# A change to a kernel

A Trainium2 kernel in raw Bass. Each change is traced through the code before it is run; then its result is given, and at the end why.

## The inputs

From the reference program:

~~~python
kernel_name = 'mk_flamingo_gated_d2_seqx_r8_3d45a7'
~~~

The reference program's inputs, by name, type and shape:

~~~text
x: float32 [8, 128, 512]
ctx_4096: float32 [8, 128, 512]
mask_1x1xSxS2_ff0: float32 [1, 1, 128, 128]
g_xattn: float32 [2]
g_ffn: float32 [2]
L0_ffn_W_base: float32 [512, 512]
L0_ffn_b_base: float32 [512]
L0_ffn_W_gate: float32 [8, 512]
L0_ffn_A: float32 [8, 16, 512]
L0_ffn_B: float32 [8, 512, 16]
L1_xattn_Wq: float32 [4096, 512]
L1_xattn_Wk: float32 [1024, 512]
L1_xattn_Wv: float32 [1024, 512]
L1_xattn_Wo: float32 [512, 4096]
L1_xattn_q_norm_w: float32 [128]
L1_xattn_k_norm_w: float32 [128]
L1_ffn_lora_A: float32 [8, 16, 512]
L1_ffn_lora_B: float32 [8, 512, 16]
L1_ffn_W: float32 [512, 512]
L1_ffn_bias: float32 [512]
L1_ffn_lora_weights: float32 [8]
~~~

## The kernel

This version passes the check below. Parts that the changes do not touch are left out, as marked.

~~~python
from contextlib import ExitStack
import concourse.bass as bass
from concourse import mybir
F32 = mybir.dt.float32
F32R = mybir.dt.float32r
ALU = mybir.AluOpType
ACT = mybir.ActivationFunctionType
AX = mybir.AxisListType
P = 128
B = 8
D = 512
CH = D // P
G = 8
HG = 4
E = 8
R = 16
ER = E * R
TOPK = 9
NEG = -(2.0 ** 127)
LN_EPS = 1e-5
RMS_EPS = 1e-5
(K_FWD, K_FWD_SW, V_ODD, V_ODD_SW, W_ODD, C_INV1, C_INV2,
 E_INV1, E_INV2, O_INV1, O_INV2, HOLD, IDENT) = range(13)
N_DFT = 13
def need(eng, sem, value, hold=False):
    if isinstance(value, int) and value <= 0:
        return
    eng.wait_ge(sem, value)
    if hold and not isinstance(value, int):
        eng.nop(nofuse=True)
def cols(start, n):
    return slice(start, start + n) if isinstance(start, int) else bass.ds(start, n)
def flamingo_kernel(nc, x, ctx_n, ctx_t, mask, gates, dft_d, wbase_d, wag_d, bb_d, bcat_d,
                    wq_d, wkv_d, wo_d, qn_d, kn_d, lA_d, lB_d, lw_d, w1_d, b1_d, out):
    with ExitStack() as top:
        def sem(name):
            return top.enter_context(nc.semaphore(name))
        def sb(stack, name, shape, dt=F32):
            return stack.enter_context(nc.sbuf_tensor(name, shape, dt))
        bank = [top.enter_context(nc.psum_tensor(f"bank{i}", [P, 512], F32)) for i in range(8)]
# ... lines 41 to 53 left out
def phase_a(nc, sem, sb, bank, xres, nT_hi, nT_lo, cT_hi, cT_lo, gate, ident, neghalf,
            x, ctx_n, ctx_t, gates, dft_d, wbase_d, wag_d, bb_d, bcat_d):
    with ExitStack() as st:
# ... lines 57 to 154 left out
        PICK = 5
        ROUTE = 7
        def xb(b):
            return xres[:, cols(b * D, D)]
        def looped(eng, slot):
            slot(0, True, False)
            slot(1, True, True)
            with eng.Fori(2, B) as b:
                slot(b, True, True)
            slot(B, False, True)
        with nc.Block() as block:
            @block.sync
            def _(sp):
                sp.dma_start(xb(0), x[0]).then_inc(ld_x[0], 16)
                sp.dma_start(ctxn[:, 0:D], ctx_n[0]).then_inc(ld_c[0], 16)
                sp.dma_start(dft[:], dft_d[:]).then_inc(ld_dft, 16)
                sp.dma_start(xres[:, D:].rearrange("p (b d) -> p b d", d=D),
                             x[1:].rearrange("b p d -> p b d")).then_inc(ld_x[1], 16)
                sp.dma_start(ctxn[:, D:].rearrange("p (b d) -> p b d", d=D),
                             ctx_n[1:].rearrange("b p d -> p b d")).then_inc(ld_c[1], 16)
                sp.dma_start(ctxt[:], ctx_t[:]).then_inc(ld_ct, 16)
            @block.gpsimd
            def _(pool):
                pool.memset(neghalf[:], -0.5).then_inc(consts, 1)
                pool.memset(ninth[:], NEG).then_inc(consts, 1)
                pool.memset(lg[:], NEG).then_inc(consts, 1)
                pool.memset(two[:], NEG).then_inc(consts, 1)
                pool.wait_ge(consts, 4)
                def inverse_root(stats, root, mv, rstd, n):
                    need(pool, stats, 2 * n + 2, hold=True)
                    pool.tensor_scalar(mv[:, 1:2], mv[:, 1:2], LN_EPS, None, ALU.add).then_inc(root, 1)
                    need(pool, root, 2 * n + 1)
                    pool.tensor_tensor(rstd[:], mv[:, 1:2], neghalf[:, 0:1], ALU.pow).then_inc(root, 1)
                def slot(b, f, h):
                    if h:
                        inverse_root(h_stats, h_root, h_mv, h_rstd, b - 1)
                        need(pool, h_norm, b)
                        pool.tensor_tensor(xb(b - 1), xb(b - 1), bb[:], ALU.add).then_inc(h_bias, 1)
                        inverse_root(g_stats, g_root, g_mv, g_rstd, b - 1)
                    if f:
                        need(pool, picked, PICK * b + PICK)
                        need(pool, w_trans, b)
                        pool.tensor_tensor(wlagn[:], wlag[:],
                                           wrec[:].unsqueeze(2).broadcast_to([P, CH, P]),
                                           ALU.mult).then_inc(w_norm, 1)
                        if isinstance(b, int) and b == 0:
                            pool.wait_ge(ld_ct, 16)
                        here = cols(b * P, P)
                        pool.tensor_copy(cT_hi[:, :, here], ctxt[:, :, here]).then_inc(ct_hi, 1)
                        need(pool, ct_hi, b + 1)
                        pool.tensor_tensor(cT_lo[:, :, here], ctxt[:, :, here], cT_hi[:, :, here].bitcast(F32),
                                           ALU.subtract).then_inc(ct_lo, 1)
                inverse_root(f_stats, f_root, f_mv, f_rstd, 0)
                need(pool, bias_gated, 1)
                def slot_pool(b, f, h):
                    slot(b, f, h)
                    if f and not (isinstance(b, int) and b >= B - 1):
                        inverse_root(f_stats, f_root, f_mv, f_rstd, b + 1)
                slot_pool(0, True, False)
                slot_pool(1, True, True)
                with pool.Fori(2, B - 1) as b:
                    slot_pool(b, True, True)
                slot_pool(B - 1, True, True)
                slot_pool(B, False, True)
            @block.scalar
            def _(act):
                act.dma_start(gates_in[:], gates[:]).then_inc(ld_g, 16)
                act.dma_start(wbase[:], wbase_d[:]).then_inc(ld_w[0], 16)
                act.dma_start(wag[:], wag_d[:]).then_inc(ld_w[1], 16)
                act.dma_start(bcat[:], bcat_d[:]).then_inc(ld_w[2], 16)
                act.dma_start(bb[:], bb_d[:]).then_inc(ld_w[3], 16)
                act.wait_ge(ld_g, 16)
                act.activation(gate[:], gates_in[:], ACT.Tanh).then_inc(tanhed, 1)
                def slot(b, f, h):
                    if f:
                        for i in range(4):
                            need(act, k_fwd, 4 * b + i + 1)
                            if i == 0:
                                need(act, o_prod, 4 * b)
                            act.activation(kf[:, i, :], bank[1 + i][:], ACT.Copy).then_inc(k_copied, 1)
                    if h:
                        need(act, h_trans, b)
                        act.activation(n1T[:].rearrange("p c t -> p (c t)"), bank[5][:],
                                       ACT.Copy).then_inc(h_copied, 1)
                    if f:
                        need(act, corr, b + 1)
                        need(act, picked, PICK * b + 3)
                        for j in range(CH):
                            act.activation(elag[:, j, :], bank[1][:, j * P:(j + 1) * P], ACT.Exp,
                                           bias=ntop[:, j:j + 1]).then_inc(e_lag, 1)
                    if h:
                        need(act, h_step, ROUTE * (b - 1) + 3)
                        act.activation(eg[:], lg[:, 0:E], ACT.Exp, bias=nlg[:]).then_inc(h_exp, 1)
                        need(act, hw_trans, b)
                        act.activation(hwT[:], bank[5][:, 0:P], ACT.Copy).then_inc(hw_copied, 1)
                    if f:
                        need(act, w_trans, b + 1)
                        act.activation(wT[:], bank[2][:], ACT.Copy).then_inc(w_copied, 1)
                    if h:
                        need(act, g_trans, b)
                        act.activation(nT_hi[:, :, cols((b - 1) * P, P)],
                                       bank[5][:].rearrange("p (c t) -> p c t", c=CH),
                                       ACT.Copy).then_inc(g_hi, 1)
                looped(act, slot)
            @block.tensor
# ... lines 260 to 330 left out
            def _(dve):
                dve.wait_ge(tanhed, 1)
                dve.wait_ge(ld_w[3], 16)
                dve.tensor_scalar(bb[:], bb[:], gate[:, 1:2], None, ALU.mult).then_inc(bias_gated, 1)
                def statistics(src, stat, mv, done, n):
                    dve.bn_stats(stat[:], src).then_inc(done, 1)
                    need(dve, done, 2 * n + 1, hold=True)
                    dve.bn_aggr(mv[:], stat[:]).then_inc(done, 1)
                def normalise(dst, src, mv, rstd, root, done, n):
                    need(dve, root, 2 * n + 2)
                    dve.tensor_scalar(dst[:], src, mv[:, 0:1], rstd[:], ALU.subtract, ALU.mult).then_inc(done, 1)
                def pick_lags(b):
                    need(dve, corr, b + 1, hold=True)
                    for j in range(CH):
                        t = dve.max(top8[:, j, :], bank[1][:, j * P:(j + 1) * P])
                    t.then_inc(picked, 1)
                    need(dve, picked, PICK * b + 1)
                    dve.tensor_scalar(ntop[:], top8[:, :, 0], -1.0, None, ALU.mult).then_inc(picked, 1)
                    for j in range(CH):
                        t = dve.match_replace(rest8[:, j, :], top8[:, j, :], bank[1][:, j * P:(j + 1) * P], NEG)
                    t.then_inc(picked, 1)
                    need(dve, picked, PICK * b + 3, hold=True)
                    for j in range(CH):
                        t = dve.max(next8[:, j, :], rest8[:, j, :])
                    t.then_inc(lag9, 1)
                    need(dve, lag9, 3 * b + 1)
                    dve.tensor_copy(ninth[:, :, 0], next8[:, :, 0]).then_inc(lag9, 1)
                    need(dve, lag9, 3 * b + 2, hold=True)
                    for j in range(CH):
                        t = dve.match_replace(rest9[:, j, :], ninth[:, j, :], rest8[:, j, :], NEG)
# ... lines 361 to 364 left out
                    for j in range(CH):
                        t = dve.scalar_tensor_tensor(wlag[:, j, :], rest9[:, j, :], NEG, elag[:, j, :],
                                                     ALU.is_equal, ALU.mult, accum_out=wsum[:, j:j + 1])
                    t.then_inc(picked, 1)
                    need(dve, picked, PICK * b + 4)
                    dve.reciprocal(wrec[:], wsum[:]).then_inc(picked, 1)
                def route(b):
                    n = ROUTE * b
                    need(dve, h_low, b + 1)
                    dve.tensor_copy(lg[:, 0:E], bank[7][:, ER:ER + E]).then_inc(h_step, 1)
                    need(dve, h_step, n + 1, hold=True)
                    dve.max(lg8[:], lg[:, 0:E]).then_inc(h_step, 1)
                    need(dve, h_step, n + 2)
                    dve.tensor_scalar(nlg[:], lg8[:, 0:1], -1.0, None, ALU.mult).then_inc(h_step, 1)
                    dve.tensor_copy(two[:, 0:2], lg8[:, 0:2]).then_inc(h_step, 1)
                    need(dve, h_step, n + 4, hold=True)
                    dve.match_replace(lgr[:], two[:], lg[:], NEG).then_inc(h_step, 1)
                    need(dve, h_step, n + 5)
                    need(dve, h_exp, b + 1)
                    dve.scalar_tensor_tensor(rw[:], lgr[:, 0:E], NEG, eg[:], ALU.is_equal, ALU.mult,
                                             accum_out=rsum[:]).then_inc(h_step, 1)
                    need(dve, h_step, n + 6)
                    dve.reciprocal(rrec[:], rsum[:]).then_inc(routed, 1)
                    need(dve, routed, 2 * b + 1)
                    dve.tensor_scalar(rwn[:], rw[:], rrec[:], None, ALU.mult).then_inc(routed, 1)
                    need(dve, routed, 2 * b + 2)
                    dve.tensor_tensor(hw[:].rearrange("p (e r) -> p e r", e=E),
                                      bank[7][:, 0:ER].rearrange("p (e r) -> p e r", e=E),
                                      rwn[:].unsqueeze(2).broadcast_to([P, E, R]), ALU.mult).then_inc(h_step, 1)
                def slot(b, f, h, more):
                    if f:
                        need(dve, q_fwd, b + 1)
                        need(dve, corr, b)
                        need(dve, k_copied, 4 * b + 1)
                        dve.tensor_tensor(prod1[:], bank[0][:], kf[:, 0, :], ALU.mult).then_inc(c_prod, 1)
                        need(dve, k_copied, 4 * b + 2)
                        dve.tensor_tensor(prod2[:], bank[0][:], kf[:, 1, :], ALU.mult).then_inc(c_prod, 1)
                    if f:
                        pick_lags(b)
                    if h:
                        route(b - 1)
                        need(dve, h_out, b)
                        need(dve, h_bias, b)
                        dve.scalar_tensor_tensor(xb(b - 1), bank[6][:], gate[:, 1:2], xb(b - 1),
                                                 ALU.mult, ALU.add).then_inc(h_added, 1)
                        need(dve, h_added, b, hold=True)
                        statistics(xb(b - 1), g_stat, g_mv, g_stats, b - 1)
                    if f:
                        need(dve, w_fwd, 2 * b + 1)
                        dve.tensor_tensor(op[:, 0, :], bank[3][:], kf[:, 0, :], ALU.mult).then_inc(o_prod, 1)
                        dve.tensor_tensor(op[:, 1, :], bank[3][:], kf[:, 1, :], ALU.mult).then_inc(o_prod, 1)
                        need(dve, w_fwd, 2 * b + 2)
                        dve.tensor_tensor(op[:, 2, :], bank[4][:], kf[:, 2, :], ALU.mult).then_inc(o_prod, 1)
                        dve.tensor_tensor(op[:, 3, :], bank[4][:], kf[:, 3, :], ALU.mult).then_inc(o_prod, 1)
                    if h:
                        need(dve, g_trans, b - 1)
                        normalise(n2, xb(b - 1), g_mv, g_rstd, g_root, g_norm, b - 1)
                    if more:
                        statistics(xb(b + 1), f_stat, f_mv, f_stats, b + 1)
                    if f:
                        need(dve, f_out, b + 1)
                        dve.scalar_tensor_tensor(xb(b), bank[0][:], gate[:, 0:1], xb(b),
                                                 ALU.mult, ALU.add).then_inc(f_added, 1)
                        need(dve, f_added, b + 1, hold=True)
                        statistics(xb(b), h_stat, h_mv, h_stats, b)
                    if more:
                        normalise(nx, xb(b + 1), f_mv, f_rstd, f_root, f_norm, b + 1)
                    if f:
                        normalise(n1, xb(b), h_mv, h_rstd, h_root, h_norm, b)
                    if h:
                        need(dve, g_trans, b)
                        need(dve, g_hi, b)
                        dve.tensor_tensor(nT_lo[:, :, cols((b - 1) * P, P)],
                                          bank[5][:].rearrange("p (c t) -> p c t", c=CH),
                                          nT_hi[:, :, cols((b - 1) * P, P)].bitcast(F32),
                                          ALU.subtract).then_inc(g_lo, 1)
                dve.wait_ge(consts, 4)
                dve.wait_ge(ld_dft, 16)
                dve.tensor_copy(ident[:], dft[:, IDENT, :]).then_inc(bias_gated, 1)
                dve.wait_ge(ld_x[0], 16)
                statistics(xb(0), f_stat, f_mv, f_stats, 0)
                normalise(nx, xb(0), f_mv, f_rstd, f_root, f_norm, 0)
                dve.wait_ge(ld_x[1], 16)
                slot(0, True, False, True)
                slot(1, True, True, True)
                with dve.Fori(2, B - 1) as b:
                    slot(b, True, True, True)
                slot(B - 1, True, True, False)
                slot(B, False, True, False)
def phase_c(nc, sem, sb, bank, xres, nT_hi, nT_lo, cT_hi, cT_lo, gate, ident, neghalf,
            mask, wq_d, wkv_d, wo_d, qn_d, kn_d):
    LAG = 4
    N = G * B
    with ExitStack() as st:
        qT_hi = sb(st, "qT_hi", [P, HG, B * P], F32R)
        qT_lo = sb(st, "qT_lo", [P, HG, B * P], F32R)
        kT_hi = sb(st, "kT_hi", [P, B * P], F32R)
        kT_lo = sb(st, "kT_lo", [P, B * P], F32R)
        v_hi = sb(st, "v_hi", [P, B * P], F32R)
        v_lo = sb(st, "v_lo", [P, B * P], F32R)
        wq_raw = sb(st, "wq_raw", [P, HG, CH * P])
        wq_hi = sb(st, "wq_hi", [P, HG, CH * P], F32R)
        wq_lo = sb(st, "wq_lo", [P, HG, CH * P], F32R)
        wo_raw = sb(st, "wo_raw", [P, HG, D])
        wo_hi = sb(st, "wo_hi", [P, HG, D], F32R)
        wo_lo = sb(st, "wo_lo", [P, HG, D], F32R)
        wkv_raw = sb(st, "wkv_raw", [P, CH * 2 * P])
        wkv_hi = sb(st, "wkv_hi", [P, CH * 2 * P], F32R)
        wkv_lo = sb(st, "wkv_lo", [P, CH * 2 * P], F32R)
        score = sb(st, "score", [P, HG, P])
        prob = sb(st, "prob", [P, HG, P])
        probn = sb(st, "probn", [P, HG, P])
        pT_hi = sb(st, "pT_hi", [P, HG * P], F32R)
        pT_lo = sb(st, "pT_lo", [P, HG * P], F32R)
        oT_hi = sb(st, "oT_hi", [P, HG * P], F32R)
# ... lines 480 to 485 left out
        norm_w = sb(st, "norm_w", [P, 2])
        wqk = sb(st, "wqk", [P, 1])
        qss = sb(st, "qss", [P, 4])
        rq = sb(st, "rq", [P, HG, B])
# ... lines 490 to 494 left out
        erec = sb(st, "erec", [P, HG])
        s_bank, q_bank, pt_bank, kv_bank, o_bank, y_bank, ss_bank, kt_bank = bank
        ld_mask = sem("c_mask_loaded")
        ld_norm = sem("c_norm_weights_loaded")
        ld_wq = [sem(f"c_wq_loaded{h}") for h in range(HG)]
        ld_wo = [sem(f"c_wo_loaded{h}") for h in range(HG)]
        ld_wkv = sem("c_wkv_loaded")
        ones_set = sem("c_ones_set")
        wqk_done = sem("c_wqk")
        wq_h = sem("c_wq_high")
        wq_l = sem("c_wq_low")
        wo_h = sem("c_wo_high")
        wo_l = sem("c_wo_low")
        wkv_h = sem("c_wkv_high")
        wkv_l = sem("c_wkv_low")
        s_done = sem("c_scores")
        q_done = sem("c_q")
        pt_done = sem("c_probs_turned")
        kv_done = sem("c_kv")
        y_done = sem("c_y")
        o_done = sem("c_o")
        kt_done = sem("c_k_turned")
        ss_done = sem("c_q_squares_summed")
        exped = sem("c_exp")
# ... lines 519 to 523 left out
        o_h = sem("c_o_high")
        k_h = sem("c_k_high")
        masked = sem("c_scores_masked")
        maxed = sem("c_max")
# ... lines 528 to 530 left out
        p_l = sem("c_p_low")
        k_nat = sem("c_k_normed")
        v_l = sem("c_v_low")
        y_add = sem("c_y_added")
        o_l = sem("c_o_low")
        k_l = sem("c_k_low")
        normed = sem("c_probs_normed")
        rq_done = sem("c_rq")
        k_eps = sem("c_k_eps")
        rk_done = sem("c_rk")
        def loops(eng, slot):
            for s in range(B - LAG, B):
                slot(-1, s)
            for s in range(B):
                slot(0, s)
            with eng.Fori(1, G - 1) as g:
                for s in range(B):
                    slot(g, s)
            for s in range(B):
                slot(G - 1, s)
            for s in range(2):
                slot(G, s)
        def on(g, s, ahead):
            return not isinstance(g, int) or 0 <= B * g + s + ahead < N
        def at(s, ahead, n=P, width=1):
            b = (s + ahead) % B
            return slice(b * P, (b + 1) * P)
        with nc.Block() as block:
            @block.sync
            def _(sp):
                def row(d, i):
                    return d[i] if isinstance(i, int) else d[bass.ds(i, 1)].rearrange("a p n -> p (a n)")
                sp.dma_start(wkv_raw[:], wkv_d[0]).then_inc(ld_wkv, 16)
                for h in range(HG):
                    sp.dma_start(wq_raw[:, h, :], wq_d[h]).then_inc(ld_wq[h], 16)
                sp.dma_start(norm_w[:, 0:1], qn_d[:]).then_inc(ld_norm, 16)
                sp.wait_ge(ld_norm, 16)
                sp.dma_start(norm_w[:, 1:2], kn_d[:]).then_inc(ld_norm, 16)
                sp.dma_start(maskt[:], mask[:]).then_inc(ld_mask, 16)
                for h in range(HG):
                    sp.dma_start(wo_raw[:, h, :], wo_d[h]).then_inc(ld_wo[h], 16)
                def refills(g):
                    need(sp, wkv_l, g + 1)
                    sp.dma_start(wkv_raw[:], row(wkv_d, g + 1)).then_inc(ld_wkv, 16)
                    for h in range(HG):
                        need(sp, wq_l, HG * g + h + 1)
                        sp.dma_start(wq_raw[:, h, :], row(wq_d, HG * (g + 1) + h)).then_inc(ld_wq[h], 16)
                    for h in range(HG):
                        need(sp, wo_l, HG * g + h + 1)
                        sp.dma_start(wo_raw[:, h, :], row(wo_d, HG * (g + 1) + h)).then_inc(ld_wo[h], 16)
                refills(0)
                with sp.Fori(1, G - 1) as g:
                    refills(g)
            @block.gpsimd
            def _(pool):
                pool.memset(ones[:], 1.0).then_inc(ones_set, 1)
                def split(raw, hi, lo, high, low, n):
                    pool.tensor_copy(hi, raw).then_inc(high, 1)
                    need(pool, high, n + 1)
                    pool.tensor_tensor(lo, raw, hi.bitcast(F32), ALU.subtract).then_inc(low, 1)
                def split_wq(g, h):
                    need(pool, ld_wq[h], 16 * g + 16)
                    need(pool, q_done, B * (g - 1) + HG + h + 1, hold=True)
                    split(wq_raw[:, h, :], wq_hi[:, h, :], wq_lo[:, h, :], wq_h, wq_l, HG * g + h)
                def split_wkv(g):
                    need(pool, ld_wkv, 16 * g + 16)
                    need(pool, kv_done, B * g, hold=True)
                    split(wkv_raw[:], wkv_hi[:], wkv_lo[:], wkv_h, wkv_l, g)
                def split_wo(g, h):
                    need(pool, ld_wo[h], 16 * g + 16)
                    need(pool, y_done, B * g, hold=True)
                    split(wo_raw[:, h, :], wo_hi[:, h, :], wo_lo[:, h, :], wo_h, wo_l, HG * g + h)
                split_wkv(0)
                for h in range(HG):
                    split_wq(0, h)
                wq_after = {2: (0,), 3: (1,), 4: (2,), 5: (3,)}
                wo_after = {1: (0, 1, 2), 2: (3,)}
                def slot(g, s):
                    n = B * g + s
                    filling = isinstance(g, int) and g < 0
                    following = not filling and on(g, 0, B)
                    if s == 4 and following:
                        split_wkv(g + 1)
                    if on(g, s, LAG):
                        need(pool, k_sq, n + LAG + 1, hold=True)
                        pool.tensor_scalar(kse[:], kss[:], P * RMS_EPS, None, ALU.add).then_inc(k_eps, 1)
                        need(pool, k_eps, n + LAG + 1)
                        need(pool, k_nat, n + LAG)
                        pool.tensor_tensor(rk[:], kse[:], neghalf[:, 0:1], ALU.pow).then_inc(rk_done, 1)
                    if on(g, s, 0):
                        need(pool, recip, n + 1)
                        need(pool, pt_done, n)
                        pool.tensor_tensor(probn[:], prob[:], erec[:].unsqueeze(2).broadcast_to([P, HG, P]),
                                           ALU.mult).then_inc(normed, 1)
                    if on(g, s, LAG):
                        need(pool, ss_out, n + LAG + 1)
                        first = 0 if s >= 4 else 4
                        pool.tensor_tensor(rq[:, s % HG, first:first + 4], qss[:], neghalf[:, 0:4],
                                           ALU.pow).then_inc(rq_done, 1)
                    if following:
                        for h in wq_after.get(s, ()):
                            split_wq(g + 1, h)
                    if not filling and on(g, 0, 0):
                        for h in wo_after.get(s, ()):
                            split_wo(g, h)
                loops(pool, slot)
            @block.scalar
            def _(act):
                def slot(g, s):
                    n = B * g + s
                    if on(g, s, 0):
                        need(act, maxed, n + 1)
                        need(act, normed, n)
                        for h in range(HG):
                            t = act.activation(prob[:, h, :], score[:, h, :], ACT.Exp, bias=nmax[:, h:h + 1],
                                               accum_out=esum[:, h:h + 1])
                        t.then_inc(exped, 1)
                    if on(g, s, LAG):
                        first = 0 if s >= 4 else 4
                        need(act, q_done, n + LAG + 1)
                        act.activation(qT_hi[:, s % HG, first * P:(first + 4) * P], q_bank[:],
                                       ACT.Copy).then_inc(q_h, 1)
                        need(act, ss_done, n + LAG)
                        act.activation(qsq[:], q_bank[:], ACT.Square).then_inc(q_sq, 1)
                    if on(g, s, -1):
                        need(act, pt_done, n)
                        act.activation(pT_hi[:], pt_bank[:], ACT.Copy).then_inc(p_h, 1)
                    if on(g, s, LAG):
                        need(act, kv_done, n + LAG + 1)
                        need(act, k_eps, n + LAG)
                        act.activation(ksq[:], kv_bank[:, 0:P], ACT.Square, accum_out=kss[:]).then_inc(k_sq, 1)
                        act.activation(v_hi[:, at(s, LAG)], kv_bank[:, P:2 * P], ACT.Copy).then_inc(v_h, 1)
                    if on(g, s, -1):
                        need(act, o_done, n)
                        need(act, y_done, n - 1)
                        act.activation(oT_hi[:], o_bank[:], ACT.Copy).then_inc(o_h, 1)
                    if on(g, s, LAG):
                        need(act, kt_done, n + LAG + 1)
                        act.activation(kT_hi[:, at(s, LAG)], kt_bank[:, 0:P], ACT.Copy,
                                       scale=wqk[:]).then_inc(k_h, 1)
                act.wait_ge(wqk_done, 2)
                loops(act, slot)
            @block.tensor
            def _(pe):
                pe.wait_ge(ones_set, 1)
                def three_pass(out, l_hi, l_lo, r_hi, r_lo, start, stop):
                    pe.matmul(out, l_hi, r_hi, start=start, stop=False)
                    pe.matmul(out, l_hi, r_lo, start=False, stop=False)
                    return pe.matmul(out, l_lo, r_hi, start=False, stop=stop)
                def scores(g, s):
                    n = B * g + s
                    need(pe, k_h, n + 1)
                    need(pe, k_l, n + 1)
                    if s % HG == 0:
                        need(pe, q_h, n + HG)
                        need(pe, q_l, n + HG)
                    need(pe, masked, n)
                    for h in range(HG):
                        t = three_pass(s_bank[:, h * P:(h + 1) * P],
                                       qT_hi[:, h, at(s, 0)], qT_lo[:, h, at(s, 0)],
                                       kT_hi[:, at(s, 0)], kT_lo[:, at(s, 0)], True, True)
                    t.then_inc(s_done, 1)
                def project_q(g, s):
                    n, h = B * g + s, s % HG
                    first = 0 if s >= 4 else 4
                    half = slice(first * P, (first + 4) * P)
                    if s >= 4:
                        need(pe, wq_l, HG * (g + 1) + h + 1)
                    need(pe, q_h, n + LAG)
                    need(pe, q_l, n + LAG)
                    need(pe, q_sq, n + LAG)
                    for c in range(CH):
                        w = slice(c * P, (c + 1) * P)
                        t = three_pass(q_bank[:], wq_hi[:, h, w], wq_lo[:, h, w],
                                       nT_hi[:, c, half], nT_lo[:, c, half], c == 0, c == CH - 1)
                    t.then_inc(q_done, 1)
                def turn_probs(g, s):
                    n = B * g + s
                    need(pe, normed, n)
                    need(pe, p_h, n - 1)
                    need(pe, p_l, n - 1)
                    for h in range(HG):
                        t = pe.transpose(pt_bank[:, h * P:(h + 1) * P], probn[:, h, :], ident[:])
                    t.then_inc(pt_done, 1)
                def project_kv(g, s):
                    n = B * g + s
                    if s == 4:
                        need(pe, wkv_l, g + 2)
                    need(pe, k_nat, n + LAG)
                    need(pe, v_h, n + LAG)
                    need(pe, v_l, n + LAG)
                    for c in range(CH):
                        w = slice(c * 2 * P, (c + 1) * 2 * P)
                        t = three_pass(kv_bank[:, 0:2 * P], cT_hi[:, c, at(s, LAG)], cT_lo[:, c, at(s, LAG)],
                                       wkv_hi[:, w], wkv_lo[:, w], c == 0, c == CH - 1)
                    t.then_inc(kv_done, 1)
                def project_out(g, s):
                    n = B * g + s
                    need(pe, o_h, n - 1)
                    need(pe, o_l, n - 1)
                    need(pe, y_add, n - 2)
                    for h in range(HG):
                        if s == 2:
                            need(pe, wo_l, HG * g + h + 1)
                        w = slice(h * P, (h + 1) * P)
                        t = three_pass(y_bank[:], oT_hi[:, w], oT_lo[:, w], wo_hi[:, h, :], wo_lo[:, h, :],
                                       h == 0, h == HG - 1)
                    t.then_inc(y_done, 1)
                def probs_v(g, s):
                    n = B * g + s
                    need(pe, p_h, n)
                    need(pe, p_l, n)
                    need(pe, o_h, n - 1)
                    need(pe, o_l, n - 1)
                    three_pass(o_bank[:], v_hi[:, at(s, -1)], v_lo[:, at(s, -1)], pT_hi[:], pT_lo[:],
                               True, True).then_inc(o_done, 1)
                def sum_squares(g, s):
                    n = B * g + s
                    need(pe, q_sq, n + LAG + 1)
                    need(pe, ss_out, n + LAG)
                    for j in range(4):
                        t = pe.matmul(ss_bank[:, j:j + 1], qsq[:, j * P:(j + 1) * P], ones[:],
                                      start=True, stop=True)
                    t.then_inc(ss_done, 1)
                def turn_k(g, s):
                    n = B * g + s
                    need(pe, k_nat, n + LAG + 1)
                    need(pe, k_h, n + LAG)
                    need(pe, k_l, n + LAG)
                    pe.transpose(kt_bank[:, 0:P], knat[:], ident[:]).then_inc(kt_done, 1)
                def slot(g, s):
                    if on(g, s, 0):
                        scores(g, s)
                    if on(g, s, -2) and s == 1:
                        project_out(g, s)
                    if on(g, s, LAG):
                        project_q(g, s)
                    if on(g, s, -1):
                        turn_probs(g, s)
                    if on(g, s, LAG):
                        project_kv(g, s)
                    if on(g, s, -2) and s not in (1, 2):
                        project_out(g, s)
                    if on(g, s, LAG):
                        sum_squares(g, s)
                    if on(g, s, -1):
                        probs_v(g, s)
                    if on(g, s, LAG):
                        turn_k(g, s)
                    if on(g, s, -2) and s == 2:
                        project_out(g, s)
                loops(pe, slot)
            @block.vector
            def _(dve):
                dve.wait_ge(ld_mask, 16)
                dve.wait_ge(ld_norm, 32)
                dve.tensor_scalar(wqk[:], norm_w[:, 0:1], float(P) ** 0.5, None, ALU.mult).then_inc(wqk_done, 1)
                dve.wait_ge(wqk_done, 1)
                dve.tensor_scalar(wqk[:], wqk[:], norm_w[:, 1:2], None, ALU.mult).then_inc(wqk_done, 1)
                dve.wait_ge(wqk_done, 2)
                def slot(g, s):
                    n = B * g + s
                    if on(g, s, 0):
                        need(dve, s_done, n + 1)
                        need(dve, exped, n)
                        if s % HG == 0:
                            need(dve, rq_done, n + HG)
                        for h in range(HG):
                            t = dve.scalar_tensor_tensor(score[:, h, :], s_bank[:, h * P:(h + 1) * P],
                                                         rq[:, h, s:s + 1], maskt[:], ALU.mult, ALU.add)
                        t.then_inc(masked, 1)
                        need(dve, masked, n + 1)
                        dve.tensor_reduce(nmax[:], score[:], AX.X, ALU.max, negate=True).then_inc(maxed, 1)
                    if on(g, s, LAG):
                        first = 0 if s >= 4 else 4
                        half = slice(first * P, (first + 4) * P)
                        need(dve, q_h, n + LAG + 1)
                        need(dve, q_sq, n + LAG + 1)
                        dve.tensor_tensor(qT_lo[:, s % HG, half], q_bank[:],
                                          qT_hi[:, s % HG, half].bitcast(F32), ALU.subtract).then_inc(q_l, 1)
                    if on(g, s, -1):
                        need(dve, p_h, n)
                        dve.tensor_tensor(pT_lo[:], pt_bank[:], pT_hi[:].bitcast(F32),
                                          ALU.subtract).then_inc(p_l, 1)
                    if on(g, s, 0):
                        need(dve, exped, n + 1)
                        need(dve, normed, n)
                        dve.reciprocal(erec[:], esum[:]).then_inc(recip, 1)
                    if on(g, s, LAG):
                        need(dve, rk_done, n + LAG + 1)
                        need(dve, kt_done, n + LAG)
                        need(dve, v_h, n + LAG + 1)
                        dve.tensor_scalar(knat[:], kv_bank[:, 0:P], rk[:], None, ALU.mult).then_inc(k_nat, 1)
                        dve.tensor_tensor(v_lo[:, at(s, LAG)], kv_bank[:, P:2 * P],
                                          v_hi[:, at(s, LAG)].bitcast(F32), ALU.subtract).then_inc(v_l, 1)
                    if on(g, s, -2) and s != 2:
                        add_out(g, s)
                    if on(g, s, LAG):
                        need(dve, ss_done, n + LAG + 1)
                        need(dve, rq_done, n + LAG)
                        dve.tensor_scalar(qss[:], ss_bank[:, 0:4], P * RMS_EPS, None, ALU.add).then_inc(ss_out, 1)
                    if on(g, s, -1):
                        need(dve, o_h, n)
                        dve.tensor_tensor(oT_lo[:], o_bank[:], oT_hi[:].bitcast(F32),
                                          ALU.subtract).then_inc(o_l, 1)
                    if on(g, s, LAG):
                        need(dve, k_h, n + LAG + 1)
                        dve.scalar_tensor_tensor(kT_lo[:, at(s, LAG)], kt_bank[:, 0:P], wqk[:],
                                                 kT_hi[:, at(s, LAG)].bitcast(F32),
                                                 ALU.mult, ALU.subtract).then_inc(k_l, 1)
                    if on(g, s, -2) and s == 2:
                        add_out(g, s)
                def add_out(g, s):
                    n = B * g + s
                    b = (s - 2) % B
                    xb = xres[:, b * D:(b + 1) * D]
                    need(dve, y_done, n - 1)
                    need(dve, y_add, n - 2)
                    dve.scalar_tensor_tensor(xb, y_bank[:], gate[:, 2:3], xb, ALU.mult, ALU.add).then_inc(y_add, 1)
                loops(dve, slot)
def phase_d(nc, sem, sb, bank, xres, gate, ident, neghalf, lA_d, lB_d, lw_d, w1_d, b1_d, out):
    with ExitStack() as st:
        lA = sb(st, "lA", [P, D])
        lB = sb(st, "lB", [P, D])
        lw = sb(st, "lw", [P, 1])
        w1 = sb(st, "w1", [P, CH, D])
        b1 = sb(st, "b1", [P, D])
        coef = sb(st, "coef", [P, 1])
        lBc = sb(st, "lBc", [P, D])
        weff = sb(st, "weff", [P, CH, D])
        we_hi = sb(st, "we_hi", [P, CH, D], F32R)
# ... lines 862 to 886 left out
        W_BANKS, T_BANKS, Y_BANKS = bank[0:4], bank[4:6], bank[6:8]
        def xb(b):
            return xres[:, b * D:(b + 1) * D]
        with nc.Block() as block:
            @block.sync
            def _(sp):
                for t, d, s_ in ((lA, lA_d, ld[0]), (lB, lB_d, ld[1]), (lw, lw_d, ld[2]), (w1, w1_d, ld[3]),
                                 (b1, b1_d, ld[4])):
                    sp.dma_start(t[:], d[:]).then_inc(s_, 16)
                for b in range(B):
                    sp.wait_ge(ysum, b + 1)
                    if b >= 2:
                        sp.wait_ge(stored[b % 2], 16 * (b // 2))
                    sp.dma_start(out[b], y[:, b % 2, :]).then_inc(stored[b % 2], 16)
                for i in range(2):
                    sp.wait_ge(stored[i], 16 * B // 2)
            @block.gpsimd
            def _(pool):
                for b in range(B):
                    i = b % 2
                    pool.wait_ge(stats, 2 * b + 2)
                    pool.tensor_scalar(mv[:, i, 1:2], mv[:, i, 1:2], LN_EPS, None, ALU.add).then_inc(root, 1)
                    pool.wait_ge(root, 2 * b + 1)
                    pool.tensor_tensor(rstd[:, i:i + 1], mv[:, i, 1:2], neghalf[:, 0:1],
                                       ALU.pow).then_inc(root, 1)
                    pool.wait_ge(coefd, 3)
                    pool.wait_ge(norm, b + 1)
                    pool.tensor_tensor(xb(b), xb(b), bg[:], ALU.add).then_inc(bias, 1)
            @block.scalar
            def _(act):
                for c in range(CH):
                    act.wait_ge(we_sum, c + 1)
                    act.activation(we_hi[:, c, :], weff[:, c, :], ACT.Copy).then_inc(we_h, 1)
                for b in range(B):
                    i = b % 2
                    act.wait_ge(turned, b + 1)
                    if b >= 2:
                        act.wait_ge(mm, b - 1)
                    act.activation(tT_hi[:, i, :], T_BANKS[i][:], ACT.Copy).then_inc(t_h, 1)
            @block.tensor
            def _(pe):
                pe.wait_ge(coefd, 2)
                pe.wait_ge(ld[0], 16)
                for c in range(CH):
                    pe.matmul(W_BANKS[c][:], lA[:, c * P:(c + 1) * P], lBc[:],
                              start=True, stop=True).then_inc(folded, 1)
                def turn(b):
                    pe.wait_ge(norm, b + 1)
                    if b >= 2:
                        pe.wait_ge(t_l, b - 1)
                    for c in range(CH):
                        t = pe.transpose(T_BANKS[b % 2][:, c * P:(c + 1) * P], n3[:, b % 2, c * P:(c + 1) * P],
                                         ident[:])
                    t.then_inc(turned, 1)
                turn(0)
                pe.wait_ge(we_l, CH)
                for b in range(B):
                    if b + 1 < B:
                        turn(b + 1)
                    i = b % 2
                    pe.wait_ge(t_h, b + 1)
                    pe.wait_ge(t_l, b + 1)
                    if b >= 2:
                        pe.wait_ge(ysum, b - 1)
                    for c in range(CH):
                        w = slice(c * P, (c + 1) * P)
                        pe.matmul(Y_BANKS[i][:], tT_hi[:, i, w], we_hi[:, c, :], start=(c == 0), stop=False)
                        pe.matmul(Y_BANKS[i][:], tT_hi[:, i, w], we_lo[:, c, :], start=False, stop=False)
                        t = pe.matmul(Y_BANKS[i][:], tT_lo[:, i, w], we_hi[:, c, :],
                                      start=False, stop=(c == CH - 1))
                    t.then_inc(mm, 1)
            @block.vector
            def _(dve):
                def layer_norm(b):
                    i = b % 2
                    dve.bn_stats(stat[:, i, :], xb(b)).then_inc(stats, 1)
                    dve.wait_ge(stats, 2 * b + 1)
                    dve.bn_aggr(mv[:, i, :], stat[:, i, :]).then_inc(stats, 1)
                def normalise(b):
                    i = b % 2
                    dve.wait_ge(root, 2 * b + 2)
                    if b >= 2:
                        dve.wait_ge(turned, b - 1)
                    dve.tensor_scalar(n3[:, i, :], xb(b), mv[:, i, 0:1], rstd[:, i:i + 1],
                                      ALU.subtract, ALU.mult).then_inc(norm, 1)
                layer_norm(0)
                for i in (1, 2, 4):
                    dve.wait_ge(ld[i], 16)
                dve.tensor_scalar(coef[:], lw[:], 2.0, None, ALU.mult).then_inc(coefd, 1)
                dve.wait_ge(coefd, 1)
                dve.tensor_scalar(lBc[:], lB[:], coef[:], None, ALU.mult).then_inc(coefd, 1)
                dve.tensor_scalar(bg[:], b1[:], gate[:, 3:4], None, ALU.mult).then_inc(coefd, 1)
                normalise(0)
                layer_norm(1)
                dve.wait_ge(ld[3], 16)
                for c in range(CH):
                    dve.wait_ge(folded, c + 1)
                    dve.tensor_tensor(weff[:, c, :], W_BANKS[c][:], w1[:, c, :], ALU.add).then_inc(we_sum, 1)
                for c in range(CH):
                    dve.wait_ge(we_h, c + 1)
                    dve.tensor_tensor(we_lo[:, c, :], weff[:, c, :], we_hi[:, c, :].bitcast(F32),
                                      ALU.subtract).then_inc(we_l, 1)
                def low_part(b):
                    dve.wait_ge(t_h, b + 1)
                    dve.tensor_tensor(tT_lo[:, b % 2, :], T_BANKS[b % 2][:], tT_hi[:, b % 2, :].bitcast(F32),
                                      ALU.subtract).then_inc(t_l, 1)
                low_part(0)
                for b in range(B):
                    if b + 1 < B:
                        normalise(b + 1)
                    if b + 2 < B:
                        layer_norm(b + 2)
                    if b + 1 < B:
                        low_part(b + 1)
                    dve.wait_ge(mm, b + 1)
                    dve.wait_ge(bias, b + 1)
                    if b >= 2:
                        dve.wait_ge(stored[b % 2], 16 * (b // 2))
                    dve.scalar_tensor_tensor(y[:, b % 2, :], Y_BANKS[b % 2][:], gate[:, 3:4], xb(b),
                                             ALU.mult, ALU.add).then_inc(ysum, 1)
def dft_constants():
    import numpy as np
# ... lines 1009 to 1024 left out
    def less_last_row(m):
        m = m.copy()
        m[:, P - 1] -= m.sum(1)
        return m
    hold = np.zeros((P, P))
# ... lines 1030 to 1033 left out
def kernel(**inputs):
# ... lines 1035 to 1038 left out
    def chunked(w):
        return w.reshape(w.shape[0], CH, P).transpose(2, 1, 0)
# ... lines 1041 to 1066 left out
    for name, v in laid.items():
        v = np.ascontiguousarray(v)
        arrays[f"in_{name}"] = v
        args.append(nc.dram_tensor(f"in_{name}", v.shape, mybir.dt.from_np(v.dtype), kind="ExternalInput").ap())
    args.append(nc.dram_tensor("out_0", (B, P, D), F32, kind="ExternalOutput").ap())
# ... lines 1072 to 1079 left out
~~~

## The check

Each version is built for the chip and then run in the instruction-level simulator with its race detector on. The run must end, and the outputs must be finite and agree with the reference within bounds. A version can fail by a data race, a semaphore race, a deadlock, NaN or inf, wrong values, a read of memory that it has not written, or a refusal by the build. The simulator fills memory that was never written with NaN and refuses most reads of bytes that still belong to an earlier tile.

## Change 1, to the kernel above

~~~diff
--- before.py
+++ after.py
@@ -455,6 +455,8 @@
             mask, wq_d, wkv_d, wo_d, qn_d, kn_d):
     LAG = 4
     N = G * B
+    WQ_SLOT = {2: (0,), 3: (1,), 4: (2,), 5: (3,)}
+    WO_SLOT = {1: (0, 1, 2, 3)}
     with ExitStack() as st:
         qT_hi = sb(st, "qT_hi", [P, HG, B * P], F32R)
         qT_lo = sb(st, "qT_lo", [P, HG, B * P], F32R)
@@ -584,33 +586,27 @@
             @block.gpsimd
             def _(pool):
                 pool.memset(ones[:], 1.0).then_inc(ones_set, 1)
-                def split(raw, hi, lo, high, low, n):
-                    pool.tensor_copy(hi, raw).then_inc(high, 1)
-                    need(pool, high, n + 1)
-                    pool.tensor_tensor(lo, raw, hi.bitcast(F32), ALU.subtract).then_inc(low, 1)
-                def split_wq(g, h):
-                    need(pool, ld_wq[h], 16 * g + 16)
-                    need(pool, q_done, B * (g - 1) + HG + h + 1, hold=True)
-                    split(wq_raw[:, h, :], wq_hi[:, h, :], wq_lo[:, h, :], wq_h, wq_l, HG * g + h)
-                def split_wkv(g):
-                    need(pool, ld_wkv, 16 * g + 16)
-                    need(pool, kv_done, B * g, hold=True)
-                    split(wkv_raw[:], wkv_hi[:], wkv_lo[:], wkv_h, wkv_l, g)
-                def split_wo(g, h):
-                    need(pool, ld_wo[h], 16 * g + 16)
-                    need(pool, y_done, B * g, hold=True)
-                    split(wo_raw[:, h, :], wo_hi[:, h, :], wo_lo[:, h, :], wo_h, wo_l, HG * g + h)
-                split_wkv(0)
+                def low_wq(g, h):
+                    need(pool, wq_h, HG * g + h + 1)
+                    pool.tensor_tensor(wq_lo[:, h, :], wq_raw[:, h, :], wq_hi[:, h, :].bitcast(F32),
+                                       ALU.subtract).then_inc(wq_l, 1)
+                def low_wkv(g):
+                    need(pool, wkv_h, g + 1)
+                    pool.tensor_tensor(wkv_lo[:], wkv_raw[:], wkv_hi[:].bitcast(F32),
+                                       ALU.subtract).then_inc(wkv_l, 1)
+                def low_wo(g, h):
+                    need(pool, wo_h, HG * g + h + 1)
+                    pool.tensor_tensor(wo_lo[:, h, :], wo_raw[:, h, :], wo_hi[:, h, :].bitcast(F32),
+                                       ALU.subtract).then_inc(wo_l, 1)
+                low_wkv(0)
                 for h in range(HG):
-                    split_wq(0, h)
-                wq_after = {2: (0,), 3: (1,), 4: (2,), 5: (3,)}
-                wo_after = {1: (0, 1, 2), 2: (3,)}
+                    low_wq(0, h)
                 def slot(g, s):
                     n = B * g + s
                     filling = isinstance(g, int) and g < 0
                     following = not filling and on(g, 0, B)
                     if s == 4 and following:
-                        split_wkv(g + 1)
+                        low_wkv(g + 1)
                     if on(g, s, LAG):
                         need(pool, k_sq, n + LAG + 1, hold=True)
                         pool.tensor_scalar(kse[:], kss[:], P * RMS_EPS, None, ALU.add).then_inc(k_eps, 1)
@@ -628,16 +624,35 @@
                         pool.tensor_tensor(rq[:, s % HG, first:first + 4], qss[:], neghalf[:, 0:4],
                                            ALU.pow).then_inc(rq_done, 1)
                     if following:
-                        for h in wq_after.get(s, ()):
-                            split_wq(g + 1, h)
+                        for h in WQ_SLOT.get(s, ()):
+                            low_wq(g + 1, h)
                     if not filling and on(g, 0, 0):
-                        for h in wo_after.get(s, ()):
-                            split_wo(g, h)
+                        for h in WO_SLOT.get(s, ()):
+                            low_wo(g, h)
                 loops(pool, slot)
             @block.scalar
             def _(act):
+                def high_wq(g, h):
+                    need(act, ld_wq[h], 16 * g + 16)
+                    need(act, q_done, B * (g - 1) + HG + h + 1)
+                    act.activation(wq_hi[:, h, :], wq_raw[:, h, :], ACT.Copy).then_inc(wq_h, 1)
+                def high_wkv(g):
+                    need(act, ld_wkv, 16 * g + 16)
+                    need(act, kv_done, B * g)
+                    act.activation(wkv_hi[:], wkv_raw[:], ACT.Copy).then_inc(wkv_h, 1)
+                def high_wo(g, h):
+                    need(act, ld_wo[h], 16 * g + 16)
+                    need(act, y_done, B * g)
+                    act.activation(wo_hi[:, h, :], wo_raw[:, h, :], ACT.Copy).then_inc(wo_h, 1)
+                high_wkv(0)
+                for h in range(HG):
+                    high_wq(0, h)
                 def slot(g, s):
                     n = B * g + s
+                    filling = isinstance(g, int) and g < 0
+                    following = not filling and on(g, 0, B)
+                    if s == 4 and following:
+                        high_wkv(g + 1)
                     if on(g, s, 0):
                         need(act, maxed, n + 1)
                         need(act, normed, n)
@@ -652,6 +667,10 @@
                                        ACT.Copy).then_inc(q_h, 1)
                         need(act, ss_done, n + LAG)
                         act.activation(qsq[:], q_bank[:], ACT.Square).then_inc(q_sq, 1)
+                    if on(g, s, LAG - 1):
+                        need(act, kt_done, n + LAG)
+                        act.activation(kT_hi[:, at(s, LAG - 1)], kt_bank[:, 0:P], ACT.Copy,
+                                       scale=wqk[:]).then_inc(k_h, 1)
                     if on(g, s, -1):
                         need(act, pt_done, n)
                         act.activation(pT_hi[:], pt_bank[:], ACT.Copy).then_inc(p_h, 1)
@@ -664,10 +683,12 @@
                         need(act, o_done, n)
                         need(act, y_done, n - 1)
                         act.activation(oT_hi[:], o_bank[:], ACT.Copy).then_inc(o_h, 1)
-                    if on(g, s, LAG):
-                        need(act, kt_done, n + LAG + 1)
-                        act.activation(kT_hi[:, at(s, LAG)], kt_bank[:, 0:P], ACT.Copy,
-                                       scale=wqk[:]).then_inc(k_h, 1)
+                    if following:
+                        for h in WQ_SLOT.get(s, ()):
+                            high_wq(g + 1, h)
+                    if not filling and on(g, 0, 0):
+                        for h in WO_SLOT.get(s, ()):
+                            high_wo(g, h)
                 act.wait_ge(wqk_done, 2)
                 loops(act, slot)
             @block.tensor
@@ -754,17 +775,19 @@
                     t.then_inc(ss_done, 1)
                 def turn_k(g, s):
                     n = B * g + s
-                    need(pe, k_nat, n + LAG + 1)
-                    need(pe, k_h, n + LAG)
-                    need(pe, k_l, n + LAG)
+                    need(pe, k_nat, n + LAG)
+                    need(pe, k_h, n + LAG - 1)
+                    need(pe, k_l, n + LAG - 1)
                     pe.transpose(kt_bank[:, 0:P], knat[:], ident[:]).then_inc(kt_done, 1)
                 def slot(g, s):
                     if on(g, s, 0):
                         scores(g, s)
+                    if on(g, s, LAG):
+                        project_q(g, s)
+                    if on(g, s, LAG - 1):
+                        turn_k(g, s)
                     if on(g, s, -2) and s == 1:
                         project_out(g, s)
-                    if on(g, s, LAG):
-                        project_q(g, s)
                     if on(g, s, -1):
                         turn_probs(g, s)
                     if on(g, s, LAG):
@@ -775,8 +798,6 @@
                         sum_squares(g, s)
                     if on(g, s, -1):
                         probs_v(g, s)
-                    if on(g, s, LAG):
-                        turn_k(g, s)
                     if on(g, s, -2) and s == 2:
                         project_out(g, s)
                 loops(pe, slot)
@@ -808,6 +829,11 @@
                         need(dve, q_sq, n + LAG + 1)
                         dve.tensor_tensor(qT_lo[:, s % HG, half], q_bank[:],
                                           qT_hi[:, s % HG, half].bitcast(F32), ALU.subtract).then_inc(q_l, 1)
+                    if on(g, s, LAG - 1):
+                        need(dve, k_h, n + LAG)
+                        dve.scalar_tensor_tensor(kT_lo[:, at(s, LAG - 1)], kt_bank[:, 0:P], wqk[:],
+                                                 kT_hi[:, at(s, LAG - 1)].bitcast(F32),
+                                                 ALU.mult, ALU.subtract).then_inc(k_l, 1)
                     if on(g, s, -1):
                         need(dve, p_h, n)
                         dve.tensor_tensor(pT_lo[:], pt_bank[:], pT_hi[:].bitcast(F32),
@@ -833,11 +859,6 @@
                         need(dve, o_h, n)
                         dve.tensor_tensor(oT_lo[:], o_bank[:], oT_hi[:].bitcast(F32),
                                           ALU.subtract).then_inc(o_l, 1)
-                    if on(g, s, LAG):
-                        need(dve, k_h, n + LAG + 1)
-                        dve.scalar_tensor_tensor(kT_lo[:, at(s, LAG)], kt_bank[:, 0:P], wqk[:],
-                                                 kT_hi[:, at(s, LAG)].bitcast(F32),
-                                                 ALU.mult, ALU.subtract).then_inc(k_l, 1)
                     if on(g, s, -2) and s == 2:
                         add_out(g, s)
                 def add_out(g, s):
~~~

### Trace

1. Hunks in order.
- H1: adds `WQ_SLOT` (same as the old `wq_after`) and `WO_SLOT = {1: (0, 1, 2, 3)}`; head 3 of wo moves from slot 2 to slot 1.
- H2: pool loses the hi copies and its waits on `ld_wq/ld_wkv/ld_wo`, `q_done`, `kv_done`, `y_done`; `low_*` waits only on `wq_h/wkv_h/wo_h`.
- H2, H3: pool slot calls `low_wkv`, `low_wq`, `low_wo`.
- H3: ACT gains `high_wq/high_wkv/high_wo` with the removed waits, without `hold`; `high_wkv(g+1)` at the start of slot 4.
- H4, H5: ACT's `kT_hi` copy moves to ahead `LAG - 1`, after the q square; `high_wq`, `high_wo` at slot end.
- H6, H7: `turn_k` waits drop by one and it moves behind `project_q`; `project_out` at s == 1 now follows it.
- H8, H9: DVE's `kT_lo` moves to ahead `LAG - 1`, after `qT_lo`.
The `slot` functions of phase C are printed whole; the buffer and semaphore declarations left out do not decide anything here.

2. Legality. ACT Copy from F32 SBUF into an F32R tile: phase D has `act.activation(we_hi[:, c, :], weff[:, c, :], ACT.Copy)` with `we_hi` F32R; both sides are 4-byte SBUF operands of at most 1024 elements, under ScalarE's free-size limit. No new buffers. The Trainium skill does not say what a wait without a following nop needs.

3. k pipeline counts. Let m = n + 3 be the item turned in slot n = 8g + s. `knat` item m is written by DVE in slot n-1, giving `k_nat` = m+1 = n+4; `turn_k` waits `k_nat >= n + LAG`. It waits `k_h, k_l >= n+3` = m, so both readers of `kt_bank` for item m-1 are done. Slot n=-4: ahead 3 gives -1, off. Slot n=-3: m=0, `k_nat >= 1`, the others skipped; ACT waits `kt_done >= 1`, DVE `k_h >= 1`. Last: n=60, m=63, `k_nat >= 64`, written in slot 59. Counts agree.

4. Can `knat` be overwritten before it is turned? DVE in slot n writes item n+4 after `need(dve, kt_done, n + LAG)`; `turn_k` of slot n (item n+3) makes `kt_done` = n+4. That wait now points at the same slot. Cycle? `turn_k(n)` needs DVE slot n-1 only (`k_nat`, `k_l`) and ACT slot n-1 (`k_h`); ahead of it on PE, `scores` needs `masked >= n` and `project_q` needs `q_h, q_l, q_sq >= n+4`, all slot n-1. No loop forms.

5. `kT_hi[:, at(s, 3)]` overwrites the column of item n-5, read by `scores` in slot n-5; ACT waits `kt_done >= n+4`, a later matmul-queue instruction, and the Trainium skill's "PSUM — Partial Sum Buffer" states that matmuls complete in program order. `kT_lo` follows through `k_h`. `scores(n)` needs `k_h >= n+1`, produced in slot n-3. ACT and DVE on `kt_bank` are separated by `need(dve, k_h, n + LAG)`.

6. wkv. `high_wkv(g+1)` in slot (g,4) waits `kv_done >= 8g+8`: items up to 8g+7, projected in slot 8g+3, the last readers of group g's hi and lo. `low_wkv` is first on pool in slot 4 and waits `wkv_h >= g+2`. ACT's slot 8g+3 needs from pool only slot 8g+3 or earlier. The refill waits `wkv_l`, which follows `wkv_h`, so both readers of raw are done.

7. wq. Group g weights of head h are read in slots (g-1, 4+h) and (g, h); the latter is q item 8g+h+4, `q_done` = 8g+h+5. `high_wq(g+1, h)` waits B·g+4+h+1, equal. It runs at the end of slot 2+h; `project_q` of slot 4+h needs `wq_l >= 4(g+1)+h+1`, two slots later. Refill order on SP: wkv(g+1), wq(g+1), wo(g+1), each behind the group-g low; wq for g+1 does not depend on wo(g). Closed by those waits.

8. wo, where is group g-1 last read? `project_out` in slot n handles item n-2 and makes `y_done` = n-1. In slot (g,1): item 8g-1, `y_done` = 8g. `high_wo(g,h)` waits exactly that, at the end of ACT slot (g,1); `low_wo` at the end of pool slot (g,1) waits `wo_h`. First use of the new weights is `project_out` at s == 2, last on PE in slot (g,2).

9. Does the new chain close a cycle? Pool's end of slot (g,1), n=8g+1, waits on the end of ACT slot n. ACT slot n needs: `maxed >= n+1` (DVE n), `normed >= n` (pool n-1), `q_done >= n+5`, `kt_done >= n+4`, `pt_done >= n`, `kv_done >= n+5`, `k_eps >= n+4` (pool n-1), `o_done >= n`, `y_done >= n-1`. PE slot n: `project_out` needs `o_h, o_l >= n-1`, `y_add >= n-2`, slot n-1. `turn_probs` needs `normed >= n`. `project_kv` needs `k_nat, v_h, v_l >= n+4`, slot n-1. `sum_squares` needs `q_sq >= n+5` (ACT n, early) and `ss_out >= n+4`. `probs_v` needs `p_h, p_l >= n`: ACT's pT copy and DVE's `pT_lo`, which sits behind the new `kT_lo` needing `k_h >= n+4`; ACT issues that before pT, after `kt_done`. DVE's `qT_lo` needs `q_sq`, whose `ss_done >= n+4` is slot n-1. Nothing there waits on pool slot n's tail. The same walk holds for slots 2 to 5 with `low_wq`.

10. Slot (g,2): ACT's oT copy needs `y_done >= n-1` = 8g+1, yet at s == 2 `project_out` is last on PE. It needs `o_h, o_l >= n-1`, `y_add >= n-2` (DVE slot n-1) and `wo_l >= 4g+h+1`, all slot n-1; ahead of it `probs_v(n)` needs only p counts and `o_h, o_l >= n-1`. PE gets there without ACT's oT copy. `high_wq` after it only delays pool's tail.

11. Prologue. ACT runs `high_wkv(0)`, `high_wq(0,h)` before `wqk_done`; `q_done` values -3..0 and `kv_done` 0 are skipped. PE slot (-1,4) waits `wq_l >= h+1`, `wkv_l >= 1`. For g=0 `high_wo` has no `y_done` wait and no earlier reader. g=7: `following` false; `high_wo(7)` waits `ld_wo >= 128`: one load plus refills 0..6 gives 8·16. g=8: `on(8,0,0)` false.

12. DMA semaphores. `ld_wq[h]` is re-incremented only after `wq_l`, which follows ACT's wait on the earlier value through `wq_h`; each wait has one possible increment. Likewise `ld_wo`, `ld_wkv`. Inside `act.Fori` the extra waits use expressions in g, each directly before an activation; the register cost is not visible.

13. Writes of lo against PE reads: pool no longer waits on `q_done`/`y_done` itself, but `wq_h`/`wo_h` is raised by an ACT instruction that did.

14. Weighing. No certain fault was found. The riskiest new access is `high_wo` overwriting `wo_hi` right after group g-1's last `project_out`, closed by `need(act, y_done, B * g)`; next is `knat`, closed by `need(dve, kt_done, n + LAG)`. The remaining risk is the dropped `hold` with two stacked register waits, and ScalarE's F32R rounding, which the lo part absorbs. The forecast is a pass.

Verdict before the run: it passes the check (chance of passing: 82 in 100).

### Result

The version passed the check.

## Why change 1 passed

A near version deadlocked:

~~~text
DeadlockException: Deadlock detected!
simulate(): machine quiescent with 17 timeline(s) still parked — deadlock:
  Core 0: ACT waits for PE, PE waits for PL, PL waits for ACT.
  The program has branches, so an instruction said to be still to come may never run.
  Core 0: ACT is stuck at I-1586 (Activation, kernel.py:685): c_y (Sem177) is 0 and must be >= 1. PE I-2460 (Matmult, kernel.py:700) would add 1, but comes 2 instru
~~~

From that version to this one:

~~~diff
--- before.py
+++ after.py
@@ -457,5 +457,5 @@
     N = G * B
     WQ_SLOT = {2: (0,), 3: (1,), 4: (2,), 5: (3,)}
-    WO_SLOT = {1: (0, 1, 2), 2: (3,)}
+    WO_SLOT = {1: (0, 1, 2, 3)}
     with ExitStack() as st:
         qT_hi = sb(st, "qT_hi", [P, HG, B * P], F32R)
~~~

The place that could most easily have broken is the wo chain of slot (g,2). At s == 2 `project_out` is the last PE work of the slot and waits `need(pe, wo_l, HG * g + h + 1)` for all four heads; it raises `y_done` to 8g+1. ACT's oT copy in the same slot waits `need(act, y_done, n - 1)`, also 8g+1, and stands before the `high_wo` calls at the slot's end. Pool's `low_wo` waits on `wo_h`, which ACT now raises.

With `WO_SLOT = {1: (0, 1, 2), 2: (3,)}` head 3 is split in slot 2. For g = 0, n = 2, ACT waits `y_done >= 1`, PE waits `wo_l >= 4`, pool reaches `low_wo(0, 3)`, which needs `wo_h >= 4`, only after `low_wq(1, 0)`, which needs `wq_h >= 5`, and both `high_wq(1, 0)` and `high_wo(0, 3)` stand behind ACT's wait. That matches the message: ACT waits for PE, PE for PL, PL for ACT, with `c_y` at 0 needing 1.

`WO_SLOT = {1: (0, 1, 2, 3)}` ends all four splits in slot 1, where ACT needs only `y_done >= 8g`, raised by `project_out` at s == 1. The original table was safe because pool made both halves itself, and its waits on ACT in the slot (such as `k_sq`) were for work ahead of the oT copy. The rule comes from the code: an engine's waits block what it issues later, so nothing may wait on work placed behind its own consumer.

The trace in hindsight. Step 10 decided it: ACT's oT copy needs `y_done >= 8g+1` while `project_out` is last on PE, and every `wo_l` count it needs comes from slot n-1. Steps 8 and 9 supplied the placement of `high_wo` and `low_wo` at the end of slot 1. Step 14 ranked the `wo_hi` overwrite as riskiest; the near run shows the narrower margin was the cycle of step 10. The pass settles the register cost left unseen in step 12 and, in the simulator only, the dropped `hold` (steps 2, 14); chip behaviour is not run.

To carry over. When a producer moves to another engine's queue in a slotted pipeline, check for each slot in the schedule table whether it now stands behind a wait on the consumer that needs its output in that same slot.
